# A change to a kernel

A Trainium2 kernel in Tile for eight cores. Each change is traced through the code before it is run; then its result is given, and at the end why.

## The inputs

From the reference program:

~~~python
kernel_name = 'mk_vit_tower_d1_tok_img768_r4_dad0ba'
~~~

The reference program's inputs, by name, type and shape, before any split over the cores:

~~~text
x: bfloat16 [16, 128, 192, 1]
L0_tok_dw_w: bfloat16 [192, 1, 7, 1]
L0_tok_pw_w: bfloat16 [192, 192]
L0_tok_pw_b: bfloat16 [192]
L0_tok_ln_g: bfloat16 [192]
L0_tok_ln_b: bfloat16 [192]
L0_attn_W_attn: bfloat16 [192, 576]
L0_attn_b_attn: bfloat16 [576]
L0_attn_W_proj: bfloat16 [192, 192]
L0_attn_b_proj: bfloat16 [192]
L0_ffn_Wr: bfloat16 [192, 8]
L0_ffn_w1: bfloat16 [8, 192, 768]
L0_ffn_w3: bfloat16 [8, 192, 768]
L0_ffn_w2: bfloat16 [8, 768, 192]
L0_ffn_s1: bfloat16 [192, 768]
L0_ffn_s3: bfloat16 [192, 768]
L0_ffn_s2: bfloat16 [768, 192]
~~~

## The kernel

This version passes the check below.

~~~python
import numpy as np
import ml_dtypes
import concourse.bass as bass
import concourse.tile as tile
from concourse import mybir
from contextlib import ExitStack
F32 = mybir.dt.float32
BF = mybir.dt.bfloat16
ALU = mybir.AluOpType
ACTF = mybir.ActivationFunctionType
AX = mybir.AxisListType
NE = 8
INNER = 768
D = 192
P = 128
CAP = 640
NEG = -1.0e30
SL = 120
def input_shard_spec():
    return {"x": (("core_a", "core_b", "hbm"), None, None, None)}
def _consts():
    tri = (np.arange(P)[:, None] < np.arange(P)[None, :]).astype(np.float64)
    ones = np.ones((P, P))
    mask = np.where(np.arange(P)[None, :] <= np.arange(P)[:, None], 0.0, NEG)
    iota = np.tile(np.repeat(np.arange(SL), NE)[None, :].astype(np.float64), (P, 1))
    c1 = np.concatenate([mask, mask, mask, tri, ones], axis=1)
    return c1.astype(ml_dtypes.bfloat16), iota.astype(ml_dtypes.bfloat16)
def kernel(tc: tile.TileContext, ins: dict, outs: list) -> None:
    nc = tc.nc
    V, S, T, G = nc.vector, nc.scalar, nc.tensor, nc.gpsimd
    out = outs[0]
    ins = {k: v[tuple(slice(None) for _ in v.shape)] for k, v in ins.items()}
    x = ins["x"]
    c1_np, iota_np = _consts()
    cb_d = nc.inline_tensor(c1_np, name="cbf")
    io_d = nc.inline_tensor(iota_np, name="ciota")
    idb_d = nc.inline_tensor(np.eye(P).astype(ml_dtypes.bfloat16), name="cidb")
    idf_d = nc.inline_tensor(np.eye(P, dtype=np.float32), name="cidf")
    with ExitStack() as st:
        cp = st.enter_context(tc.sbuf_pool(name="const", bufs=1))
        wp = st.enter_context(tc.sbuf_pool(name="wts", bufs=1))
        ap_ = st.enter_context(tc.sbuf_pool(name="acts", bufs=1))
        wk = st.enter_context(tc.sbuf_pool(name="work", bufs=4))
        ps = st.enter_context(tc.psum_pool(name="ps", bufs=1))
        def psS(shape, dt=F32, name="pS"):
            return ps.tile(shape, dt, tag="S", bufs=4, name=name)
        def psT(shape, dt=F32, name="pT"):
            return ps.tile(shape, dt, tag="T", bufs=2, name=name)
        def psO(shape, dt=F32, name="pO"):
            return ps.tile(shape, dt, tag="O", bufs=2, name=name)
        x_sb = cp.tile([P, 2, D], BF, name="x_sb")
        nc.sync.dma_start(out=x_sb[:], in_=x[:, :, :, 0].rearrange("b l d -> l b d"))
        identt = cp.tile([P, P], BF, name="ident")
        nc.scalar.dma_start(out=identt[:], in_=idb_d[:, :])
        ident = identt[:]
        dw_sb = cp.tile([96, 2, 7], BF, name="dw_sb")
        nc.sync.dma_start(out=dw_sb[:], in_=ins["L0_tok_dw_w"].rearrange("(c p) a k b -> p c (a k b)", p=96))
        pw_sb = cp.tile([96, 2, D], BF, name="pw_sb")
        nc.scalar.dma_start(out=pw_sb[:], in_=ins["L0_tok_pw_w"].rearrange("(c p) d -> p c d", p=96))
        pwT = cp.tile([97, 2, D], BF, name="pwT")
        nc.sync.dma_start(out=pwT[96:97, 1, :], in_=ins["L0_tok_pw_b"].unsqueeze(0))
        gb = cp.tile([P, 2, D], BF, name="gb")
        nc.scalar.dma_start(out=gb[:, 0, :], in_=ins["L0_tok_ln_g"].partition_broadcast(P))
        nc.sync.dma_start(out=gb[:, 1, :], in_=ins["L0_tok_ln_b"].partition_broadcast(P))
        wa = cp.tile([97, 2, 3 * D], BF, name="wa")
        nc.scalar.dma_start(out=wa[0:96], in_=ins["L0_attn_W_attn"].rearrange("(c p) n -> p c n", p=96))
        nc.sync.dma_start(out=wa[96:97, 1, :], in_=ins["L0_attn_b_attn"].unsqueeze(0))
        cb = cp.tile([P, 5 * P], BF, name="cb")
        nc.scalar.dma_start(out=cb[:], in_=cb_d[:, :])
        mask3 = cb[:, 0:3 * P]
        tri = cb[:, 3 * P:4 * P]
        ones = cb[:, 4 * P:5 * P]
        wpj = cp.tile([97, 2, D], BF, name="wpj")
        nc.sync.dma_start(out=wpj[0:96], in_=ins["L0_attn_W_proj"].rearrange("(c p) n -> p c n", p=96))
        nc.sync.dma_start(out=wpj[96:97, 1, :], in_=ins["L0_attn_b_proj"].unsqueeze(0))
        wr = cp.tile([P, 2, NE], BF, name="wr")
        nc.sync.dma_start(out=wr[:, 0, :], in_=ins["L0_ffn_Wr"][0:P, :])
        nc.sync.dma_start(out=wr[0:64, 1, :], in_=ins["L0_ffn_Wr"][P:D, :])
        idf = cp.tile([P, P], F32, name="idf")
        nc.sync.dma_start(out=idf[:], in_=idf_d[:, :])
        iota = cp.tile([P, SL, NE], BF, name="iota")
        nc.sync.dma_start(out=iota[:].rearrange("p a b -> p (a b)"), in_=io_d[:, :])
        sA = wp.tile([P, 2, INNER], BF, name="sA")
        sB = wp.tile([P, INNER], BF, name="sB")
        s2 = wp.tile([P, 6, D], BF, name="s2")
        nc.sync.dma_start(out=sA[:, 0, :], in_=ins["L0_ffn_s1"][0:P, :])
        nc.sync.dma_start(out=sA[:, 1, :], in_=ins["L0_ffn_s3"][0:P, :])
        nc.sync.dma_start(out=sB[0:64, :], in_=ins["L0_ffn_s1"][P:D, :])
        nc.sync.dma_start(out=sB[64:128, :], in_=ins["L0_ffn_s3"][P:D, :])
        nc.sync.dma_start(out=s2[:], in_=ins["L0_ffn_s2"].rearrange("(c p) n -> p c n", p=P))
        wts = {}
        for e0, e1 in ((0, 2), (2, 4), (4, 8)):
            n = e1 - e0
            a1 = wp.tile([P, n, INNER], BF, name=f"a1_{e0}")
            a3 = wp.tile([P, n, INNER], BF, name=f"a3_{e0}")
            b = wp.tile([P, n, INNER], BF, name=f"b_{e0}")
            c = wp.tile([P, n, 6, D], BF, name=f"w2_{e0}")
            nc.sync.dma_start(out=a1[:], in_=ins["L0_ffn_w1"][e0:e1, 0:P, :].rearrange("e p n -> p e n"))
            nc.sync.dma_start(out=a3[:], in_=ins["L0_ffn_w3"][e0:e1, 0:P, :].rearrange("e p n -> p e n"))
            nc.sync.dma_start(out=b[0:64], in_=ins["L0_ffn_w1"][e0:e1, P:D, :].rearrange("e p n -> p e n"))
            nc.sync.dma_start(out=b[64:128], in_=ins["L0_ffn_w3"][e0:e1, P:D, :].rearrange("e p n -> p e n"))
            for i in range(n):
                nc.sync.dma_start(out=c[:, i], in_=ins["L0_ffn_w2"][e0 + i].rearrange("(c p) n -> p c n", p=P))
                wts[e0 + i] = (a1[:, i, :], a3[:, i, :], b[:, i, :], c[:, i])
        nhalf = cp.tile([P, 1], F32, name="nhalf")
        G.memset(nhalf[:], -0.5)
        xT = cp.tile([96, 2, 2, 134], BF, name="xT")
        G.memset(xT[:, :, :, 0:3], 0.0)
        G.memset(xT[:, :, :, 131:134], 0.0)
        chi = [ap_.tile([97, 2, P], BF, name=f"chi{s}") for s in range(2)]
        aT = [ap_.tile([97, 2, P], BF, name=f"aT{s}") for s in range(2)]
        oT = [ap_.tile([97, 2, P], BF, name=f"oT{s}") for s in range(2)]
        v_sb = [ap_.tile([P, 12, 17], BF, name=f"v{s}") for s in range(2)]
        wap = ap_.tile([97, 2, 24, 32], BF, name="wap")
        for s in range(2):
            G.memset(chi[s][96:97, 1, :], 1.0)
        G.memset(wap[:], 0.0)
        for s in range(2):
            G.memset(aT[s][96:97, 1, :], 1.0)
            G.memset(oT[s][96:97, 1, :], 1.0)
            G.memset(v_sb[s][:, :, 16:17], 1.0)
        w3p = ap_.tile([P, 2, 2, 64], BF, name="w3p")
        oh3 = ap_.tile([P, 2, 2, 64], BF, name="oh3")
        G.memset(w3p[:], 0.0)
        G.memset(oh3[:], 0.0)
        def rstd_of(mv, eps, name):
            r = wk.tile([P, 1], F32, name=name)
            V.tensor_scalar(r[:], mv[:, 1:2], float(eps), None, op0=ALU.add)
            G.tensor_tensor(r[:], r[:], nhalf[:], op=ALU.pow)
            return r
        def stats(src, name):
            st6 = wk.tile([P, 6], F32, name="st6" + name)
            mv = wk.tile([P, 2], F32, name="mv" + name)
            V.bn_stats(st6[:], src)
            V.bn_aggr(mv[:], st6[:])
            return mv
        diag = cp.tile([96, 14, 96], BF, name="diag")
        dwv = dw_sb[:].rearrange("p c k -> p (c k)")
        pxT = []
        for s in range(2):
            p_ = psT([96, 2, P], BF, name="pxT")
            for c in range(2):
                T.transpose(p_[:, c, :], x_sb[:, s, c * 96:(c + 1) * 96], ident)
            (S.copy if s == 0 else V.tensor_copy)(xT[:, :, s, 3:131], p_[:])
        for c in range(2):
            V.tensor_tensor(diag[:, 7 * c:7 * c + 7, :], ident[0:96, 0:96].unsqueeze(1).to_broadcast([96, 7, 96]),
                            dwv[:, 7 * c:7 * c + 7].unsqueeze(2).to_broadcast([96, 7, 96]), op=ALU.mult)
        ppw = psT([96, 2, D], BF, name="ppw")
        for c in range(2):
            for ec in range(2):
                T.transpose(ppw[:, c, ec * 96:(ec + 1) * 96], pw_sb[:, ec, c * 96:(c + 1) * 96], ident[0:96, 0:96])
        S.copy(pwT[0:96], ppw[:])
        clo = []
        for s in range(2):
            pc = psS([96, 2, P], name="pc")
            for c in range(2):
                for k in range(7):
                    T.matmul(pc[:, c, :], lhsT=diag[:, c * 7 + k, :], rhs=xT[:, c, s, k:k + P], start=(k == 0), stop=(k == 6))
            S.copy(chi[s][0:96], pc[:])
            l = ap_.tile([96, 2, P], BF, name=f"clo{s}")
            V.tensor_tensor(l[:], pc[:], chi[s][0:96], op=ALU.subtract)
            clo.append(l)
        py = []
        for s in range(2):
            p_ = psS([P, D], name="py")
            for c in range(2):
                kk = 96 + c
                T.matmul(p_[:], lhsT=chi[s][0:kk, c, :], rhs=pwT[0:kk, c, :], start=(c == 0), stop=False)
            for c in range(2):
                T.matmul(p_[:], lhsT=clo[s][:, c, :], rhs=pwT[0:96, c, :], start=False, stop=(c == 1))
            py.append(p_)
        for c in range(2):
            kk = 96 + c
            G.tensor_copy(wap[0:kk, c, :, 0:16], wa[0:kk, c, 0:384].rearrange("p (h i) -> p h i", i=16))
        h = []
        for s in range(2):
            mv = stats(py[s][:], "a")
            rs = rstd_of(mv, 1e-6, "rs1")
            t1 = wk.tile([P, D], F32, name="t1")
            V.scalar_tensor_tensor(t1[:], py[s][:], mv[:, 0:1], gb[:, 0, :], op0=ALU.subtract, op1=ALU.mult)
            t2 = wk.tile([P, D], F32, name="t2")
            V.scalar_tensor_tensor(t2[:], t1[:], rs[:], gb[:, 1, :], op0=ALU.mult, op1=ALU.add)
            hh = ap_.tile([P, D], F32, name=f"h{s}")
            S.activation(hh[:], t2[:], ACTF.Relu)
            h.append(hh)
        for s in range(2):
            mv = stats(h[s][:], "b")
            rs = rstd_of(mv, 1e-5, "rs2")
            a_sb = wk.tile([P, D], BF, name="a_sb")
            V.tensor_scalar(a_sb[:], h[s][:], mv[:, 0:1], rs[:], op0=ALU.subtract, op1=ALU.mult)
            pa = psT([96, 2, P], BF, name="paT")
            for c in range(2):
                T.transpose(pa[:, c, :], a_sb[:, c * 96:(c + 1) * 96], ident)
            S.copy(aT[s][0:96], pa[:])
        wapf = wap[:].rearrange("p c h i -> p c (h i)")
        qs, ks = [], []
        for s in range(2):
            tl = []
            for w in range(2):
                pq = psS([P, 3, P], name="pq")
                for g in range(3):
                    for c in range(2):
                        kk = 96 + c
                        o = (3 * w + g) * P
                        T.matmul(pq[:, g, :], lhsT=wapf[0:kk, c, o:o + P], rhs=aT[s][0:kk, c, :], start=(c == 0), stop=(c == 1))
                t_ = ap_.tile([P, 3, P], BF, name=f"qk{s}{w}")
                if w == 0:
                    S.activation(t_[:], pq[:], ACTF.Copy, scale=0.25)
                else:
                    V.tensor_copy(t_[:], pq[:])
                tl.append(t_)
            qs.append(tl[0])
            ks.append(tl[1])
            pv = psT([P, D], name="pv")
            for c in range(2):
                kk = 96 + c
                T.matmul(pv[:], lhsT=aT[s][0:kk, c, :], rhs=wa[0:kk, c, 384:576], start=(c == 0), stop=(c == 1))
            S.copy(v_sb[s][:, :, 0:16], pv[:].rearrange("p (h i) -> p h i", i=16))
        fT = ap_.tile([P, 2, 2 * P], BF, name="fT")
        fTlo = ap_.tile([P, 2, 2 * P], BF, name="fTlo")
        f_hi = ap_.tile([P, 2, 2 * P], BF, name="f_hi")
        h2h = ap_.tile([P, 2, D], BF, name="h2h")
        h2l = ap_.tile([P, 2, D], BF, name="h2l")
        for s in range(2):
            sl = slice(s * P, (s + 1) * P)
            po = psO([P, 12, 17], name="po")
            for j in range(4):
                sc = psS([P, 3, P], name="sc")
                T.matmul(sc[:], lhsT=ident, rhs=mask3.rearrange("p (a b) -> p a b", a=3), start=True, stop=False)
                for g in range(3):
                    T.matmul(sc[:, g, :], lhsT=qs[s][32 * j:32 * j + 16, g, :], rhs=ks[s][32 * j:32 * j + 16, g, :],
                             start=False, stop=(g == 2))
                nm = wk.tile([P, 3], F32, name="nm")
                V.tensor_reduce(nm[:], sc[:], axis=AX.X, op=ALU.max, negate=True)
                pr = wk.tile([P, 3, P], BF, name="pr")
                for g in range(3):
                    S.activation(pr[:, g, :], sc[:, g, :], ACTF.Exp, bias=nm[:, g:g + 1], scale=1.0)
                pt = psT([P, 3, P], BF, name="pt")
                for g in range(3):
                    T.transpose(pt[:, g, :], pr[:, g, :], ident)
                prT = wk.tile([P, 3, P], BF, name="prT")
                V.tensor_copy(prT[:], pt[:])
                for g in range(3):
                    hd = 4 * g + j
                    T.matmul(po[:, hd, :], lhsT=prT[:, g, :], rhs=v_sb[s][:, hd, :], start=True, stop=True)
            rr = wk.tile([P, 12], F32, name="rr")
            V.reciprocal(rr[:], po[:, :, 16])
            o_sb = wk.tile([P, 12, 16], BF, name="o_sb")
            V.tensor_tensor(o_sb[:], po[:, :, 0:16], rr[:].unsqueeze(2).to_broadcast([P, 12, 16]), op=ALU.mult)
            poT = psT([96, 2, P], BF, name="poT")
            of = o_sb[:].rearrange("p a b -> p (a b)")
            for c in range(2):
                T.transpose(poT[:, c, :], of[:, c * 96:(c + 1) * 96], ident)
            S.copy(oT[s][0:96], poT[:])
            pj = psT([P, D], name="pj")
            for c in range(2):
                kk = 96 + c
                T.matmul(pj[:], lhsT=oT[s][0:kk, c, :], rhs=wpj[0:kk, c, :], start=(c == 0), stop=(c == 1))
            hh = ap_.tile([P, D], F32, name=f"h2_{s}")
            V.tensor_tensor(hh[:], h[s][:], pj[:], op=ALU.add)
            mv = stats(hh[:], "c")
            rs = rstd_of(mv, 1e-5, "rs3")
            ff = wk.tile([P, 2 * P], F32, name="ff")
            V.tensor_scalar(ff[:, 0:D], hh[:], mv[:, 0:1], rs[:], op0=ALU.subtract, op1=ALU.mult)
            V.tensor_copy(ff[:, D:2 * P], ff[:, P:D])
            pf = psT([P, 2, P], F32, name="pf")
            for c in range(2):
                T.transpose(pf[:, c, :], ff[:, c * P:(c + 1) * P], idf[:])
            S.copy(fT[:, :, sl], pf[:])
            V.tensor_tensor(fTlo[:, :, sl], pf[:], fT[:, :, sl], op=ALU.subtract)
            G.tensor_copy(f_hi[:, s, :], ff[:])
            G.tensor_copy(h2h[:, s, :], hh[:])
            G.tensor_tensor(h2l[:, s, :], hh[:], h2h[:, s, :], op=ALU.subtract)
        pl = psT([P, 2, NE], name="pl")
        for s in range(2):
            sl = slice(s * P, (s + 1) * P)
            T.matmul(pl[:, s, :], lhsT=fT[:, 0, sl], rhs=wr[:, 0, :], start=True, stop=False)
            T.matmul(pl[:, s, :], lhsT=fT[0:64, 1, sl], rhs=wr[0:64, 1, :], start=False, stop=False)
            T.matmul(pl[:, s, :], lhsT=fTlo[:, 0, sl], rhs=wr[:, 0, :], start=False, stop=False)
            T.matmul(pl[:, s, :], lhsT=fTlo[0:64, 1, sl], rhs=wr[0:64, 1, :], start=False, stop=True)
        lg = ap_.tile([P, 2, NE], F32, name="lg")
        V.tensor_copy(lg[:], pl[:])
        m8 = ap_.tile([P, 2, 8], F32, name="m8")
        for s in range(2):
            V.max(m8[:, s, :], lg[:, s, :])
        mk = ap_.tile([P, 2, NE], BF, name="mk")
        V.tensor_tensor(mk[:], lg[:], m8[:, :, 1:2].to_broadcast([P, 2, NE]), op=ALU.is_ge)
        pp = psT([P, 2, NE], name="pp")
        T.matmul(pp[:], lhsT=tri, rhs=mk[:], start=True, stop=False)
        T.matmul(pp[:, 1, :], lhsT=ones, rhs=mk[:, 0, :], start=False, stop=True)
        off = ap_.tile([P, 2, NE], F32, name="off")
        V.tensor_scalar(off[:], mk[:], -1000.0, 1000.0, op0=ALU.mult, op1=ALU.add)
        posm = ap_.tile([P, 2, NE], BF, name="posm")
        V.tensor_tensor(posm[:], pp[:], off[:], op=ALU.add)
        Dh = ap_.tile([P, 2, SL, NE], BF, name="Dh")
        HS = SL // 2
        for hf in range(2):
            for s in range(2):
                V.tensor_tensor(Dh[:, s, hf * HS:(hf + 1) * HS, :], iota[:, hf * HS:(hf + 1) * HS, :],
                                posm[:, s, :].unsqueeze(1).to_broadcast([P, HS, NE]), op=ALU.is_equal)
        lgm = wk.tile([P, 2, NE], F32, name="lgm")
        V.tensor_tensor(lgm[:], lg[:], m8[:, :, 0:1].to_broadcast([P, 2, NE]), op=ALU.subtract)
        pe = wk.tile([P, 2, NE], F32, name="pe_")
        S.activation(pe[:], lgm[:], ACTF.Exp)
        def gate_up(w1a, w3a, wb, ra, rb, dst, n):
            for c0 in range(0, 6, 3 if 3 * n <= 512 else 2):
                per = 3 if 3 * n <= 512 else 2
                pg = psS([P, per, n], name="pg")
                pu = psS([P, per, n], name="pu")
                for i in range(per):
                    o = slice((c0 + i) * P, (c0 + i + 1) * P)
                    T.matmul(pg[:, i, :], lhsT=w1a[:, o], rhs=ra, start=True, stop=False)
                    T.matmul(pu[:, i, :], lhsT=w3a[:, o], rhs=ra, start=True, stop=False)
                    T.matmul(pg[:, i, :], lhsT=wb[0:64, o], rhs=rb[0:64], start=False, stop=True)
                    T.matmul(pu[:, i, :], lhsT=wb[64:128, o], rhs=rb[64:128], start=False, stop=True)
                sg = wk.tile([P, per, n], BF, name="sg")
                S.activation(sg[:], pg[:], ACTF.Silu)
                V.tensor_tensor(dst[:, c0:c0 + per, :], sg[:], pu[:], op=ALU.mult)
        sact = ap_.tile([P, 6, 2 * P], BF, name="sact")
        gate_up(sA[:, 0, :], sA[:, 1, :], sB[:], fT[:, 0, :], fT[:, 1, :], sact, 2 * P)
        xe = ap_.tile([P, 2, NE, SL], BF, name="xe")
        Dhf = Dh[:].rearrange("p s a e -> p s (a e)")
        for hf in range(2):
            for c in range(2):
                px = psT([P, HS, NE], name="px")
                for s in range(2):
                    T.matmul(px[:].rearrange("p a e -> p (a e)"), lhsT=f_hi[:, s, c * P:(c + 1) * P],
                             rhs=Dhf[:, s, hf * HS * NE:(hf + 1) * HS * NE], start=(s == 0), stop=(s == 1))
                (S.copy if c == 0 else V.tensor_copy)(xe[:, c, :, hf * HS:(hf + 1) * HS], px[:].rearrange("p a e -> p e a"))
        z = wk.tile([P, 2], F32, name="z")
        V.tensor_reduce(z[:], pe[:], axis=AX.X, op=ALU.add)
        V.reciprocal(z[:], z[:])
        pn = wk.tile([P, 2, NE], F32, name="pn")
        V.tensor_tensor(pn[:], pe[:], z[:].unsqueeze(2).to_broadcast([P, 2, NE]), op=ALU.mult)
        V.tensor_tensor(pn[:], pn[:], mk[:], op=ALU.mult)
        dn = wk.tile([P, 2], F32, name="dn")
        V.tensor_reduce(dn[:], pn[:], axis=AX.X, op=ALU.add)
        V.tensor_scalar(dn[:], dn[:], 1e-9, None, op0=ALU.max)
        V.reciprocal(dn[:], dn[:])
        Wt = ap_.tile([P, 2, NE], F32, name="Wt")
        V.tensor_tensor(Wt[:], pn[:], dn[:].unsqueeze(2).to_broadcast([P, 2, NE]), op=ALU.mult)
        r1 = wk.tile([P, 2, NE], F32, name="r1")
        V.tensor_copy(w3p[:, :, 0, 0:8], Wt[:])
        V.tensor_tensor(r1[:], Wt[:], w3p[:, :, 0, 0:8], op=ALU.subtract)
        V.tensor_copy(w3p[:, :, 0, 8:16], r1[:])
        V.tensor_tensor(w3p[:, :, 0, 16:24], r1[:], w3p[:, :, 0, 8:16], op=ALU.subtract)
        V.tensor_copy(w3p[:, :, 1, 0:24], w3p[:, :, 0, 0:24])
        pw3 = psO([P, 2, P], BF, name="pw3")
        for s in range(2):
            T.transpose(pw3[:, s, :], w3p[:, s].rearrange("p k e -> p (k e)"), ident)
        wmine = ap_.tile([88, 2 * P], BF, name="wmine")
        V.tensor_copy(wmine[:], pw3[0:88].rearrange("p s t -> p (s t)"))
        wall = ap_.tile([88, 8, 2 * P], BF, name="wall")
        with tc.collective(replica_groups=[list(range(8))], shared_outs=[wall[:]], sems=1) as cc:
            (recv,) = cc.sems
            inc = cc.remote_dma_broadcast_einops(wall[:], wmine[:], remote_sem=recv, repeat="R p f -> S p R f")
            cc.wait_inc(recv, inc, acquire=[wall[:]])
        oh = ap_.tile([P, 2, 2, NE], F32, name="oh")
        for k in range(2):
            V.tensor_tensor(oh[:, :, k, :], lg[:], m8[:, :, k:k + 1].to_broadcast([P, 2, NE]), op=ALU.is_equal)
        for q in range(3):
            G.tensor_copy(oh3[:, :, :, 8 * q:8 * q + 8], oh[:])
        wtmp = wk.tile([P, 2, 2, NE], F32, name="wtmp")
        for k in range(2):
            V.tensor_tensor(wtmp[:, :, k, :], oh[:, :, k, :], Wt[:], op=ALU.mult)
        wsel = ap_.tile([P, 2, 2], F32, name="wsel")
        V.tensor_reduce(wsel[:], wtmp[:], axis=AX.X, op=ALU.add)
        nwsel = ap_.tile([P, 2], F32, name="nwsel")
        V.tensor_scalar(nwsel[:], wsel[:, :, 1], -1.0, None, op0=ALU.mult)
        poh = psO([P, 2, P], BF, name="poh")
        for s in range(2):
            T.transpose(poh[:, s, :], oh3[:, s].rearrange("p k e -> p (k e)"), ident)
        ohT = ap_.tile([P, 2, P], BF, name="ohT")
        V.tensor_copy(ohT[:], poh[:])
        wallf = wall[:].rearrange("p r t -> p (r t)")
        cnt = ap_.tile([P, 2, 2, 4], F32, name="cnt")
        def rank_piece(s, q):
            pk = [psO([P, 512], name=f"prank{k}") for k in range(2)]
            for k in range(2):
                b = 64 * k
                T.matmul(pk[k][:], lhsT=ohT[b:b + 24, s, :], rhs=wallf[b:b + 24, q * 512:(q + 1) * 512], start=True, stop=True)
            junk = wk.tile([P, 512], BF, name="junk")
            V.tensor_scalar(junk[:], pk[0][:], wsel[:, s, 0:1], None, op0=ALU.is_gt, op1=ALU.add,
                            accum_out=cnt[:, s, 0, q:q + 1])
            junk2 = wk.tile([P, 512], BF, name="junk2")
            S.activation(junk2[:], pk[1][:], ACTF.Sign, bias=nwsel[:, s:s + 1], scale=1.0, accum_out=cnt[:, s, 1, q:q + 1])
        C = ap_.tile([SL, NE, 2 * P], BF, name="C")
        def build_C():
            rank = wk.tile([P, 2, 2], F32, name="rank")
            V.tensor_reduce(rank[:], cnt[:], axis=AX.X, op=ALU.add)
            V.tensor_scalar(rank[:, :, 1], rank[:, :, 1], 2047.0, 0.5, op0=ALU.add, op1=ALU.mult)
            vw = wk.tile([P, 2, 2], F32, name="vw")
            V.scalar_tensor_tensor(vw[:], rank[:], CAP - 0.25, wsel[:], op0=ALU.is_lt, op1=ALU.mult)
            Wv = wk.tile([P, 2, 2, NE], F32, name="Wv")
            V.tensor_tensor(Wv[:], oh[:], vw[:].unsqueeze(3).to_broadcast([P, 2, 2, NE]), op=ALU.mult)
            Wb = wk.tile([P, 2, NE], BF, name="Wb")
            V.tensor_tensor(Wb[:], Wv[:, :, 0, :], Wv[:, :, 1, :], op=ALU.add)
            Dw = ap_.tile([P, 2, SL, NE], BF, name="Dw")
            for s in range(2):
                V.tensor_tensor(Dw[:, s], Dh[:, s], Wb[:, s, :].unsqueeze(1).to_broadcast([P, SL, NE]), op=ALU.mult)
                for hf in range(2):
                    pC = psO([SL, 4, P], BF, name="pC")
                    for e4 in range(4):
                        T.transpose(pC[:, e4, :], Dw[:, s, :, 4 * hf + e4], ident)
                    (S.copy if hf == 0 else V.tensor_copy)(C[:, 4 * hf:4 * hf + 4, s * P:(s + 1) * P], pC[:])
        eo = ap_.tile([SL, NE, D], BF, name="eo")
        acts = {}
        def second(e):
            peo = psT([SL, D], name="peo")
            for ic in range(6):
                T.matmul(peo[:], lhsT=acts[e][:, ic, :], rhs=wts[e][3][:, ic, :], start=(ic == 0), stop=(ic == 5))
            S.copy(eo[:, e, :], peo[:])
        for e in range(NE):
            act = wk.tile([P, 6, SL], BF, name="act")
            acts[e] = act
            w1a, w3a, wb, _ = wts[e]
            gate_up(w1a, w3a, wb, xe[:, 0, e, :], xe[:, 1, e, :], act, SL)
            if e >= 1:
                second(e - 1)
            if 2 <= e <= 5:
                for i in (0, 1):
                    u = 2 * (e - 2) + i
                    rank_piece(u // 4, u % 4)
            if e == 6:
                build_C()
        second(NE - 1)
        o_out = ap_.tile([P, 2, D], BF, name="o_out")
        for j in range(2):
            pO = psO([P, D], name="pO")
            for s in range(2):
                T.matmul(pO[64 * s:64 * s + 64, :], lhsT=ident[:, j::2], rhs=h2h[:, s, :], start=True, stop=False)
                T.matmul(pO[64 * s:64 * s + 64, :], lhsT=ident[:, j::2], rhs=h2l[:, s, :], start=False, stop=False)
            for ic in range(6):
                T.matmul(pO[:], lhsT=sact[:, ic, j::2], rhs=s2[:, ic, :], start=False, stop=False)
            for e in range(NE):
                T.matmul(pO[:], lhsT=C[:, e, j::2], rhs=eo[:, e, :], start=False, stop=(e == NE - 1))
            (S.copy if j == 0 else V.tensor_copy)(o_out[:, j, :], pO[:])
        every = ap_.tile([P, 8, 2 * D], BF, name="every")
        with tc.collective(replica_groups=[list(range(8))], shared_outs=[every[:]], sems=1) as cc:
            (recv,) = cc.sems
            inc = cc.remote_dma_broadcast_einops(every[:], o_out[:].rearrange("p s d -> p (s d)"), remote_sem=recv,
                                                 repeat="R p f -> S p R f")
            cc.wait_inc(recv, inc, acquire=[every[:]])
        nc.sync.dma_start(out=out[:, :, :].flatten().rearrange("(r p f) -> p r f", r=8, p=P), in_=every[:])
~~~

## The check

Each version is built for the chip and then run in the instruction-level simulator with its race detector on. The run must end, and the outputs must be finite and agree with the reference within bounds. A version can fail by a data race, a semaphore race, a deadlock, NaN or inf, wrong values, a read of memory that it has not written, or a refusal by the build. The simulator fills memory that was never written with NaN and refuses most reads of bytes that still belong to an earlier tile. Tile gives a tile its slot at its first write; tiles of one tag take their slots in the order in which the code first writes them, while other ready work may be reordered; a deadlock over slots is found when the kernel is built.

## Change 1, to the kernel above

~~~diff
--- before.py
+++ after.py
@@ -73,9 +73,8 @@
         wpj = cp.tile([97, 2, D], BF, name="wpj")
         nc.sync.dma_start(out=wpj[0:96], in_=ins["L0_attn_W_proj"].rearrange("(c p) n -> p c n", p=96))
         nc.sync.dma_start(out=wpj[96:97, 1, :], in_=ins["L0_attn_b_proj"].unsqueeze(0))
-        wr = cp.tile([P, 2, NE], BF, name="wr")
-        nc.sync.dma_start(out=wr[:, 0, :], in_=ins["L0_ffn_Wr"][0:P, :])
-        nc.sync.dma_start(out=wr[0:64, 1, :], in_=ins["L0_ffn_Wr"][P:D, :])
+        wr = cp.tile([96, 2, NE], BF, name="wr")
+        nc.sync.dma_start(out=wr[:], in_=ins["L0_ffn_Wr"].rearrange("(c p) n -> p c n", p=96))
         idf = cp.tile([P, P], F32, name="idf")
         nc.sync.dma_start(out=idf[:], in_=idf_d[:, :])
         iota = cp.tile([P, SL, NE], BF, name="iota")
@@ -102,6 +101,8 @@
             for i in range(n):
                 nc.sync.dma_start(out=c[:, i], in_=ins["L0_ffn_w2"][e0 + i].rearrange("(c p) n -> p c n", p=P))
                 wts[e0 + i] = (a1[:, i, :], a3[:, i, :], b[:, i, :], c[:, i])
+        zeros = cp.tile([P, 512], BF, name="zeros")
+        V.memset(zeros[:], 0.0)
         nhalf = cp.tile([P, 1], F32, name="nhalf")
         G.memset(nhalf[:], -0.5)
         xT = cp.tile([96, 2, 2, 134], BF, name="xT")
@@ -123,6 +124,22 @@
         oh3 = ap_.tile([P, 2, 2, 64], BF, name="oh3")
         G.memset(w3p[:], 0.0)
         G.memset(oh3[:], 0.0)
+        fR = ap_.tile([P, 2, 2 * P], BF, name="fR")
+        xR = ap_.tile([P, 2, NE, SL], BF, name="xR")
+        G.memset(fR[64:128, 0, :], 0.0)
+        G.memset(fR[0:64, 1, :], 0.0)
+        G.memset(xR[64:128, 0], 0.0)
+        G.memset(xR[0:64, 1], 0.0)
+        def warm(n, gate=None):
+            if gate is not None:
+                g_ = wk.tile([P, 2], BF, name="gate")
+                S.copy(g_[:], gate)
+            for _ in range(n):
+                pw_ = psO([P, 512], name="pwarm")
+                if gate is None:
+                    T.matmul(pw_[:], lhsT=zeros[:, 0:P], rhs=zeros[:], start=True, stop=True)
+                else:
+                    T.matmul(pw_[0:2, :], lhsT=g_[:], rhs=zeros[:], start=True, stop=True)
         def rstd_of(mv, eps, name):
             r = wk.tile([P, 1], F32, name=name)
             V.tensor_scalar(r[:], mv[:, 1:2], float(eps), None, op0=ALU.add)
@@ -134,8 +151,10 @@
             V.bn_stats(st6[:], src)
             V.bn_aggr(mv[:], st6[:])
             return mv
+        ms = st.enter_context(tc.manual_schedule(engines={mybir.EngineType.PE}))
         diag = cp.tile([96, 14, 96], BF, name="diag")
         dwv = dw_sb[:].rearrange("p c k -> p (c k)")
+        warm(8)
         pxT = []
         for s in range(2):
             p_ = psT([96, 2, P], BF, name="pxT")
@@ -172,9 +191,16 @@
         for c in range(2):
             kk = 96 + c
             G.tensor_copy(wap[0:kk, c, :, 0:16], wa[0:kk, c, 0:384].rearrange("p (h i) -> p h i", i=16))
+        pws = psT([96, NE], name="pws")
+        for c in range(2):
+            T.matmul(pws[:], lhsT=ones[0:96, 0:96], rhs=wr[:, c, :], start=(c == 0), stop=(c == 1))
+        wc = ap_.tile([96, 2, NE], F32, name="wc")
+        for c in range(2):
+            V.scalar_tensor_tensor(wc[:, c, :], pws[:], -1.0 / D, wr[:, c, :], op0=ALU.mult, op1=ALU.add)
         h = []
         for s in range(2):
             mv = stats(py[s][:], "a")
+            warm(2, mv[:])
             rs = rstd_of(mv, 1e-6, "rs1")
             t1 = wk.tile([P, D], F32, name="t1")
             V.scalar_tensor_tensor(t1[:], py[s][:], mv[:, 0:1], gb[:, 0, :], op0=ALU.subtract, op1=ALU.mult)
@@ -183,8 +209,10 @@
             hh = ap_.tile([P, D], F32, name=f"h{s}")
             S.activation(hh[:], t2[:], ACTF.Relu)
             h.append(hh)
+            warm(2, hh[:, 0:2])
         for s in range(2):
             mv = stats(h[s][:], "b")
+            warm(2, mv[:])
             rs = rstd_of(mv, 1e-5, "rs2")
             a_sb = wk.tile([P, D], BF, name="a_sb")
             V.tensor_scalar(a_sb[:], h[s][:], mv[:, 0:1], rs[:], op0=ALU.subtract, op1=ALU.mult)
@@ -216,37 +244,52 @@
                 kk = 96 + c
                 T.matmul(pv[:], lhsT=aT[s][0:kk, c, :], rhs=wa[0:kk, c, 384:576], start=(c == 0), stop=(c == 1))
             S.copy(v_sb[s][:, :, 0:16], pv[:].rearrange("p (h i) -> p h i", i=16))
-        fT = ap_.tile([P, 2, 2 * P], BF, name="fT")
-        fTlo = ap_.tile([P, 2, 2 * P], BF, name="fTlo")
+        fT = ap_.tile([P, 2 * P], BF, name="fT")
         f_hi = ap_.tile([P, 2, 2 * P], BF, name="f_hi")
         h2h = ap_.tile([P, 2, D], BF, name="h2h")
         h2l = ap_.tile([P, 2, D], BF, name="h2l")
-        for s in range(2):
-            sl = slice(s * P, (s + 1) * P)
-            po = psO([P, 12, 17], name="po")
-            for j in range(4):
+        rs3 = ap_.tile([P, 2], F32, name="rs3")
+        pl = [None]
+        po, h2 = [None, None], [None, None]
+        def scores(s, jp):
+            scs = []
+            for j in (2 * jp, 2 * jp + 1):
                 sc = psS([P, 3, P], name="sc")
                 T.matmul(sc[:], lhsT=ident, rhs=mask3.rearrange("p (a b) -> p a b", a=3), start=True, stop=False)
-                for g in range(3):
-                    T.matmul(sc[:, g, :], lhsT=qs[s][32 * j:32 * j + 16, g, :], rhs=ks[s][32 * j:32 * j + 16, g, :],
-                             start=False, stop=(g == 2))
+                scs.append(sc)
+            for g in range(3):
+                for i in range(2):
+                    b = 32 * (2 * jp + i)
+                    T.matmul(scs[i][:, g, :], lhsT=qs[s][b:b + 16, g, :], rhs=ks[s][b:b + 16, g, :], start=False, stop=(g == 2))
+            prs = []
+            for i in range(2):
                 nm = wk.tile([P, 3], F32, name="nm")
-                V.tensor_reduce(nm[:], sc[:], axis=AX.X, op=ALU.max, negate=True)
+                V.tensor_reduce(nm[:], scs[i][:], axis=AX.X, op=ALU.max, negate=True)
                 pr = wk.tile([P, 3, P], BF, name="pr")
                 for g in range(3):
-                    S.activation(pr[:, g, :], sc[:, g, :], ACTF.Exp, bias=nm[:, g:g + 1], scale=1.0)
+                    S.activation(pr[:, g, :], scs[i][:, g, :], ACTF.Exp, bias=nm[:, g:g + 1], scale=1.0)
+                prs.append(pr)
+            return prs
+        def values(s, jp, prs):
+            if jp == 0:
+                po[s] = psO([P, 12, 17], name="po")
+            prT = []
+            for i in range(2):
                 pt = psT([P, 3, P], BF, name="pt")
                 for g in range(3):
-                    T.transpose(pt[:, g, :], pr[:, g, :], ident)
-                prT = wk.tile([P, 3, P], BF, name="prT")
-                V.tensor_copy(prT[:], pt[:])
+                    T.transpose(pt[:, g, :], prs[i][:, g, :], ident)
+                t_ = wk.tile([P, 3, P], BF, name="prT")
+                V.tensor_copy(t_[:], pt[:])
+                prT.append(t_)
+            for i in range(2):
                 for g in range(3):
-                    hd = 4 * g + j
-                    T.matmul(po[:, hd, :], lhsT=prT[:, g, :], rhs=v_sb[s][:, hd, :], start=True, stop=True)
+                    hd = 4 * g + 2 * jp + i
+                    T.matmul(po[s][:, hd, :], lhsT=prT[i][:, g, :], rhs=v_sb[s][:, hd, :], start=True, stop=True)
+        def project(s):
             rr = wk.tile([P, 12], F32, name="rr")
-            V.reciprocal(rr[:], po[:, :, 16])
+            V.reciprocal(rr[:], po[s][:, :, 16])
             o_sb = wk.tile([P, 12, 16], BF, name="o_sb")
-            V.tensor_tensor(o_sb[:], po[:, :, 0:16], rr[:].unsqueeze(2).to_broadcast([P, 12, 16]), op=ALU.mult)
+            V.tensor_tensor(o_sb[:], po[s][:, :, 0:16], rr[:].unsqueeze(2).to_broadcast([P, 12, 16]), op=ALU.mult)
             poT = psT([96, 2, P], BF, name="poT")
             of = o_sb[:].rearrange("p a b -> p (a b)")
             for c in range(2):
@@ -258,33 +301,55 @@
                 T.matmul(pj[:], lhsT=oT[s][0:kk, c, :], rhs=wpj[0:kk, c, :], start=(c == 0), stop=(c == 1))
             hh = ap_.tile([P, D], F32, name=f"h2_{s}")
             V.tensor_tensor(hh[:], h[s][:], pj[:], op=ALU.add)
+            h2[s] = hh
+        def logits(s):
+            ph = psT([96, 2, P], F32, name="ph")
+            for c in range(2):
+                T.transpose(ph[:, c, :], h2[s][:, c * 96:(c + 1) * 96], idf[:])
+            hT = wk.tile([96, 2, P], F32, name="hT")
+            S.copy(hT[:], ph[:])
+            if s == 0:
+                pl[0] = psO([P, 2, NE], name="pl")
+            for c in range(2):
+                T.matmul(pl[0][:, s, :], lhsT=hT[:, c, :], rhs=wc[:, c, :], start=(c == 0), stop=(c == 1))
+        def norm3(s):
+            hh = h2[s]
             mv = stats(hh[:], "c")
-            rs = rstd_of(mv, 1e-5, "rs3")
-            ff = wk.tile([P, 2 * P], F32, name="ff")
-            V.tensor_scalar(ff[:, 0:D], hh[:], mv[:, 0:1], rs[:], op0=ALU.subtract, op1=ALU.mult)
-            V.tensor_copy(ff[:, D:2 * P], ff[:, P:D])
-            pf = psT([P, 2, P], F32, name="pf")
-            for c in range(2):
-                T.transpose(pf[:, c, :], ff[:, c * P:(c + 1) * P], idf[:])
-            S.copy(fT[:, :, sl], pf[:])
-            V.tensor_tensor(fTlo[:, :, sl], pf[:], fT[:, :, sl], op=ALU.subtract)
-            G.tensor_copy(f_hi[:, s, :], ff[:])
+            V.tensor_scalar(rs3[:, s:s + 1], mv[:, 1:2], 1e-5, None, op0=ALU.add)
+            G.tensor_tensor(rs3[:, s:s + 1], rs3[:, s:s + 1], nhalf[:], op=ALU.pow)
+            V.tensor_scalar(f_hi[:, s, 0:D], hh[:], mv[:, 0:1], rs3[:, s:s + 1], op0=ALU.subtract, op1=ALU.mult)
+            G.tensor_copy(f_hi[:, s, D:2 * P], f_hi[:, s, P:D])
             G.tensor_copy(h2h[:, s, :], hh[:])
             G.tensor_tensor(h2l[:, s, :], hh[:], h2h[:, s, :], op=ALU.subtract)
-        pl = psT([P, 2, NE], name="pl")
-        for s in range(2):
+        def f_transposed(s):
             sl = slice(s * P, (s + 1) * P)
-            T.matmul(pl[:, s, :], lhsT=fT[:, 0, sl], rhs=wr[:, 0, :], start=True, stop=False)
-            T.matmul(pl[:, s, :], lhsT=fT[0:64, 1, sl], rhs=wr[0:64, 1, :], start=False, stop=False)
-            T.matmul(pl[:, s, :], lhsT=fTlo[:, 0, sl], rhs=wr[:, 0, :], start=False, stop=False)
-            T.matmul(pl[:, s, :], lhsT=fTlo[0:64, 1, sl], rhs=wr[0:64, 1, :], start=False, stop=True)
-        lg = ap_.tile([P, 2, NE], F32, name="lg")
-        V.tensor_copy(lg[:], pl[:])
+            pf = psT([P, 2, P], BF, name="pf")
+            for c in range(2):
+                T.transpose(pf[:, c, :], f_hi[:, s, c * P:(c + 1) * P], ident)
+            S.copy(fT[:, sl], pf[:, 0, :])
+            S.copy(fR[0:64, 0, sl], pf[0:64, 1, :])
+            S.copy(fR[64:128, 1, sl], pf[64:128, 1, :])
+        b0 = scores(0, 0)
+        b1 = scores(0, 1)
+        values(0, 0, b0)
+        b2 = scores(1, 0)
+        values(0, 1, b1)
+        b3 = scores(1, 1)
+        project(0)
+        values(1, 0, b2)
+        logits(0)
+        norm3(0)
+        values(1, 1, b3)
+        project(1)
+        f_transposed(0)
+        logits(1)
+        pl = pl[0]
         m8 = ap_.tile([P, 2, 8], F32, name="m8")
         for s in range(2):
-            V.max(m8[:, s, :], lg[:, s, :])
+            V.max(m8[:, s, :], pl[:, s, :])
         mk = ap_.tile([P, 2, NE], BF, name="mk")
-        V.tensor_tensor(mk[:], lg[:], m8[:, :, 1:2].to_broadcast([P, 2, NE]), op=ALU.is_ge)
+        V.tensor_tensor(mk[:], pl[:], m8[:, :, 1:2].to_broadcast([P, 2, NE]), op=ALU.is_ge)
+        norm3(1)
         pp = psT([P, 2, NE], name="pp")
         T.matmul(pp[:], lhsT=tri, rhs=mk[:], start=True, stop=False)
         T.matmul(pp[:, 1, :], lhsT=ones, rhs=mk[:, 0, :], start=False, stop=True)
@@ -298,11 +363,15 @@
             for s in range(2):
                 V.tensor_tensor(Dh[:, s, hf * HS:(hf + 1) * HS, :], iota[:, hf * HS:(hf + 1) * HS, :],
                                 posm[:, s, :].unsqueeze(1).to_broadcast([P, HS, NE]), op=ALU.is_equal)
+        lg = ap_.tile([P, 2, NE], F32, name="lg")
+        V.tensor_copy(lg[:], pl[:])
+        f_transposed(1)
         lgm = wk.tile([P, 2, NE], F32, name="lgm")
         V.tensor_tensor(lgm[:], lg[:], m8[:, :, 0:1].to_broadcast([P, 2, NE]), op=ALU.subtract)
+        V.tensor_tensor(lgm[:], lgm[:], rs3[:].unsqueeze(2).to_broadcast([P, 2, NE]), op=ALU.mult)
         pe = wk.tile([P, 2, NE], F32, name="pe_")
-        S.activation(pe[:], lgm[:], ACTF.Exp)
-        def gate_up(w1a, w3a, wb, ra, rb, dst, n):
+        exp_router = S.activation(pe[:], lgm[:], ACTF.Exp)
+        def gate_up(w1a, w3a, wb, ra, rg, ru, dst, n):
             for c0 in range(0, 6, 3 if 3 * n <= 512 else 2):
                 per = 3 if 3 * n <= 512 else 2
                 pg = psS([P, per, n], name="pg")
@@ -310,15 +379,15 @@
                 for i in range(per):
                     o = slice((c0 + i) * P, (c0 + i + 1) * P)
                     T.matmul(pg[:, i, :], lhsT=w1a[:, o], rhs=ra, start=True, stop=False)
+                    T.matmul(pg[:, i, :], lhsT=wb[:, o], rhs=rg, start=False, stop=True)
                     T.matmul(pu[:, i, :], lhsT=w3a[:, o], rhs=ra, start=True, stop=False)
-                    T.matmul(pg[:, i, :], lhsT=wb[0:64, o], rhs=rb[0:64], start=False, stop=True)
-                    T.matmul(pu[:, i, :], lhsT=wb[64:128, o], rhs=rb[64:128], start=False, stop=True)
+                    T.matmul(pu[:, i, :], lhsT=wb[:, o], rhs=ru, start=False, stop=True)
                 sg = wk.tile([P, per, n], BF, name="sg")
                 S.activation(sg[:], pg[:], ACTF.Silu)
                 V.tensor_tensor(dst[:, c0:c0 + per, :], sg[:], pu[:], op=ALU.mult)
         sact = ap_.tile([P, 6, 2 * P], BF, name="sact")
-        gate_up(sA[:, 0, :], sA[:, 1, :], sB[:], fT[:, 0, :], fT[:, 1, :], sact, 2 * P)
-        xe = ap_.tile([P, 2, NE, SL], BF, name="xe")
+        gate_up(sA[:, 0, :], sA[:, 1, :], sB[:], fT[:], fR[:, 0, :], fR[:, 1, :], sact, 2 * P)
+        xe = ap_.tile([P, NE, SL], BF, name="xe")
         Dhf = Dh[:].rearrange("p s a e -> p s (a e)")
         for hf in range(2):
             for c in range(2):
@@ -326,7 +395,12 @@
                 for s in range(2):
                     T.matmul(px[:].rearrange("p a e -> p (a e)"), lhsT=f_hi[:, s, c * P:(c + 1) * P],
                              rhs=Dhf[:, s, hf * HS * NE:(hf + 1) * HS * NE], start=(s == 0), stop=(s == 1))
-                (S.copy if c == 0 else V.tensor_copy)(xe[:, c, :, hf * HS:(hf + 1) * HS], px[:].rearrange("p a e -> p e a"))
+                hsl = slice(hf * HS, (hf + 1) * HS)
+                if c == 0:
+                    S.copy(xe[:, :, hsl], px[:].rearrange("p a e -> p e a"))
+                else:
+                    V.tensor_copy(xR[0:64, 0, :, hsl], px[0:64].rearrange("p a e -> p e a"))
+                    S.copy(xR[64:128, 1, :, hsl], px[64:128].rearrange("p a e -> p e a"))
         z = wk.tile([P, 2], F32, name="z")
         V.tensor_reduce(z[:], pe[:], axis=AX.X, op=ALU.add)
         V.reciprocal(z[:], z[:])
@@ -414,7 +488,7 @@
             act = wk.tile([P, 6, SL], BF, name="act")
             acts[e] = act
             w1a, w3a, wb, _ = wts[e]
-            gate_up(w1a, w3a, wb, xe[:, 0, e, :], xe[:, 1, e, :], act, SL)
+            gate_up(w1a, w3a, wb, xe[:, e, :], xR[:, 0, e, :], xR[:, 1, e, :], act, SL)
             if e >= 1:
                 second(e - 1)
             if 2 <= e <= 5:
~~~

### Trace

1. The hunks, in order.
 - `wr` becomes [96, 2, NE], loaded by one DMA.
 - `zeros` [P, 512] BF is new, with a VectorE memset.
 - `fR` and `xR` are new, with half-partition GpSimd memsets. `warm` is new and uses tag O and a `gate` tag in `wk`.
 - `manual_schedule` on PE is entered, then `warm(8)`.
 - `pws` (tag T) and `wc` are new, and three gated `warm(2, ...)` calls sit in the norm loops.
 - The attention loop is split into `scores`, `values`, `project`, `logits`, `norm3`, `f_transposed`, interleaved over s. `fTlo` and `ff` go, `fT` halves, `pl` moves to tag O, and `rs3` and `hT` are new.
 - `m8` and `mk` read `pl`; `lg` is copied later; `lgm` is multiplied by `rs3`.
 - `gate_up` takes `rg` and `ru` with full-K `wb`; `xe` halves, and its remainder goes to `xR`.

2. Router algebra. `rearrange("(c p) n...")` puts row 96c+p at partition p. `pws` sums `ones[0:96, 0:96]` against both halves, so every one of its 96 partitions holds the column sum over 192 rows. `wc` is `pws * (-1/D) + wr`, the column-centred weight. `hT[:, c, :]` holds features 96c to 96c+95, matching `wc[:, c, :]`. So `pl` equals sum((h2-mean)·wr), the old logit without its rstd factor. That factor is positive per token, so the top-two order is unchanged. Does the softmax get it back? Yes, in `lgm[:], lgm[:], rs3[:]...op=ALU.mult`, before the Exp. `oh` compares `lg` with `m8`; `lg` is an fp32 copy of the same `pl` from which `m8` came, so equality is exact.

3. Precision and operand legality. `hT` and `wc` are both F32, so the matmul is fp32 by fp32, K=96, M=128, N=8. `ph` is F32 for an F32 transpose with `idf`. The old path carried features as a bf16 high and low part; this one carries more bits. `wc` takes one PSUM input (`pws`) and one SBUF input; `mk` takes `pl` from PSUM and `m8` from SBUF. The Trainium skill's page on PSUM limits a VectorE instruction to one tensor input from PSUM, which both respect.

4. The bank of `pl`. s=0 runs c=0 (start) and c=1 (stop) in `logits(0)`; s=1 starts later in `logits(1)`. Does the second start destroy the first result? It clears written-bits of the bank, not data, and group 0 has already finished. Columns 0-7 stay readable.

5. `scores`. For jp=0, two `sc` tiles take mask matmuls over full K, then for g=0..2 the order is i=0 at partition 0, i=1 at partition 32. Adjacent matmuls sit in different row tiles. Do two row tiles write one bank? `scs[0]` and `scs[1]` are separate tiles of 1536 bytes, one bank each; each bank sees one row tile only. For jp=1 the bases are 64 and 96, same pattern. Each group has start on the mask alone and accumulates thereafter.

6. Slots of tag S (4). `scores(0,0)` takes 1-2 and `scores(0,1)` 3-4. `scores(1,0)` needs 1-2, freed by `nm` and the Exps of b0. Those Exps write `pr` 1-2 of 4 and wait on no later PE work. `scores(1,0)` reuses `pr` 1-2, read by the transposes in `values(0,0, b0)`, called before it. `scores(1,1)` reuses 3-4, read in `values(0,1, b1)`, also called before. `prT` also has four slots, each freed by matmuls within its own `values` call. With PE in code order there is no cycle.

7. Slots of tag O (2). Eight `pwarm` tiles, then twelve gated ones, alternate; no one reads them, so each is free when its matmul ends. Then `po[0]` and `po[1]` (first written in `values(1,0)`), with `project(0)` reading `po[0]` before that. `pl` is first written in `logits(0)` and takes the slot of `po[0]`, freed by `o_sb`. `po[1]` is used until `project(1)`. `pw3` then takes that slot. `poh` needs another slot: `pl` ends at `V.tensor_copy(lg[:], pl[:])`, which needs only `logits(1)`. `prank` pairs follow, both slots free after the copies. This closes.

8. Slots of tag T (2). The sequence after `pws` is `paT`, `pv`, `pt` pairs, `poT`, `pj`, `pt` pair, `ph`, `pt` pair, `poT`, `pj`, `pf`, `ph`, `pp`, `pf`, `px`, `peo`. Does any holder wait on a later PE instruction? `pws` is freed by `wc`; `pj` by `h2`; `ph` by `hT`; `pf` by three ScalarE copies; `pp` by `posm`. None depends on PE work behind the next taker. `f_transposed(0)` needs `f_hi` from `norm3(0)`, called earlier; `f_transposed(1)` follows `norm3(1)`.

9. PE order against the collective. `pw3` transposes precede every matmul on `wallf`; each core sends `wmine` without needing another core's data. The first `rank_piece` comes at e=2. PE can stall there, but the data it awaits is produced by work ahead of it on all eight cores.

10. `fR` coverage. `f_hi[:, s, D:2 * P]` copies columns 128-191, so transposed chunk 1 holds features 128-191 in partitions 0-63 and again in 64-127. `S.copy(fR[0:64, 0, sl], ...)` and `S.copy(fR[64:128, 1, sl], ...)` fill two quarters; `G.memset(fR[64:128, 0, :], 0.0)` and `G.memset(fR[0:64, 1, :], 0.0)` fill the others. With `wb` rows 0-63 from w1 and 64-127 from w3, `rg` zeros the w3 rows and `ru` the w1 rows. No row is left unwritten, so no NaN times zero.

11. `xR` the same. hsl runs 0:60 then 60:120, writing `xR[0:64, 0]` and `xR[64:128, 1]`; the opposite halves are memset for all NE and SL. `px` chunk 1 carries the duplicate. `xe[:, e, :]` is [128, 120], matching `act`. VectorE and ScalarE both read one `px` bank in different quadrants; Tile serializes these two same-bank reads of one tile in any case.

12. `warm` operands. `zeros` is written before the first matmul by `V.memset`. `gate` tiles hold `mv` or `hh[:, 0:2]`, both finite and written. Output `pw_[0:2, :]` is 2 KiB wide, one bank. Nothing consumes it.

13. `norm3` chain. `rs3[:, s:s+1]` goes VectorE, GpSimd pow in place, VectorE scalar: Tile's tracked dependencies. `pl = pl[0]` rebinds only after both `logits` calls. `exp_router` and `ms` go unused. Space growth is a few KiB: `zeros` 1 KiB, `fR` 1 KiB, `xR` 3.75 KiB, `hT` matched by removed `ff`, less `xe` and `fT` savings.

14. No fault was found. The riskiest new access is the full-K read of `fR` and `xR`, closed by the four half memsets; next is PE in fixed order over the two-slot tags, closed by the call order in steps 6 to 8. The inner rules of `manual_schedule` are not printed. The forecast is a pass.

Verdict before the run: it passes the check (chance of passing: 86 in 100).

### Result

The version passed the check.

## Why change 1 passed

A near version produced NaN or inf:

~~~text
concourse.bass_interp.WorkerFailure: Worker process crashed during simulation: 1 (exit code 1), 2 (exit code 1), 3 (exit code 1), 4 (exit code 1), 5 (exit code 1), 6 (exit code 1), 7 (exit code 1), 8 (exit code 1)
Worker 1 raised bass_rust.NonfiniteError: the PE array's copy of I-305's weights has 2 nan elements, 0.390625%
(The other workers' errors are in this exception's `raised`, and on stderr.)
~~~

From that version to this one:

~~~diff
--- before.py
+++ after.py
@@ -132,4 +132,7 @@
         G.memset(xR[0:64, 1], 0.0)
         def warm(n, gate=None):
+            if gate is not None:
+                g_ = wk.tile([P, 2], BF, name="gate")
+                S.copy(g_[:], gate)
             for _ in range(n):
                 pw_ = psO([P, 512], name="pwarm")
@@ -137,6 +140,5 @@
                     T.matmul(pw_[:], lhsT=zeros[:, 0:P], rhs=zeros[:], start=True, stop=True)
                 else:
-                    m = gate.shape[1]
-                    T.matmul(pw_[0:m, :], lhsT=gate, rhs=zeros[:], start=True, stop=True)
+                    T.matmul(pw_[0:2, :], lhsT=g_[:], rhs=zeros[:], start=True, stop=True)
         def rstd_of(mv, eps, name):
             r = wk.tile([P, 1], F32, name=name)
@@ -199,5 +201,5 @@
         for s in range(2):
             mv = stats(py[s][:], "a")
-            warm(2, mv[:].bitcast(BF))
+            warm(2, mv[:])
             rs = rstd_of(mv, 1e-6, "rs1")
             t1 = wk.tile([P, D], F32, name="t1")
@@ -208,8 +210,8 @@
             S.activation(hh[:], t2[:], ACTF.Relu)
             h.append(hh)
-            warm(2, t2[:, 0:64].bitcast(BF))
+            warm(2, hh[:, 0:2])
         for s in range(2):
             mv = stats(h[s][:], "b")
-            warm(2, mv[:].bitcast(BF))
+            warm(2, mv[:])
             rs = rstd_of(mv, 1e-5, "rs2")
             a_sb = wk.tile([P, D], BF, name="a_sb")
~~~

The near version broke at the gate of the warm-up matmuls, whose bytes become PE weights. In this version `S.copy(g_[:], gate)` converts the F32 statistics by value into a BF tile, and `lhsT=g_[:]` is that tile, so finite statistics give finite weights.

The near version passed `mv[:].bitcast(BF)` straight in as `lhsT=gate`. A bitcast converts nothing. Each F32 becomes two bf16 elements, and the lower one consists of mantissa bits. When its exponent field is all ones and its fraction is not zero, it is a NaN, although the F32 value is finite.

The message fits this. `mv` is [P, 2] F32, so the bitcast gives 128 × 4 = 512 weights, and 2 of 512 is 0.390625%. About one NaN is expected by chance among 256 low halves. Which of the two `mv` call sites, each reached once per s, I-305 belongs to is not named.

The deciding rule comes from the code (a bitcast keeps bits, a copy converts) and from the message (the simulator refuses NaN in weights). No printed line reads `pwarm`, so the NaN would have stayed in scratch. A chip run of either version is not run.

The trace in hindsight. The forecast was right. Step 12 decided the point the near version exposes, but it closed only on the gate tiles being "finite and written". It did not name the value conversion in `S.copy(g_[:], gate)`. A finite, written source was not enough, as the near version shows.

Step 5 is false in "each bank sees one row tile only". The mask matmul with `lhsT=ident` contracts all 128 partitions into the same `sc` bank, so each bank sees a full-array matmul and then matmuls from one row tile, which use 16 of its 32 rows.

The pass settles, for the checker, the slot orders of steps 6 to 8 and the zeroed halves of steps 10 and 11. Step 14 left the inner rules of `manual_schedule` open as unprinted; the build accepted this use of it.

To carry over. When an F32 tile is fed to a bf16 matmul only as a timing gate, check whether it is converted by value or bitcast: the low halves of finite F32 numbers can be bf16 NaN, and the simulator refuses NaN weights even if the product is never read.
